# A change to a kernel

A Trainium2 kernel in raw Bass for eight cores. Each change is traced through the code before it is run; then its result is given, and at the end why.

## The inputs

From the reference program:

~~~python
kernel_name = 'mk_seq_postln_d1_jaxref_2048_b321e4'
~~~

The reference program's inputs, by name, type and shape, before any split over the cores:

~~~text
L0_attn_hidden_states: float32 [8, 2048, 2048]
L0_attn_q_a_w: float32 [1536, 2048]
L0_attn_q_a_ln_w: float32 [1536]
L0_attn_q_b_w: float32 [3072, 1536]
L0_attn_kv_a_w: float32 [576, 2048]
L0_attn_kv_a_ln_w: float32 [512]
L0_attn_kv_b_w: float32 [4096, 512]
L0_attn_o_w: float32 [2048, 2048]
L0_ffn_gate_w: float32 [5632, 2048]
L0_ffn_up_w: float32 [5632, 2048]
L0_ffn_down_w: float32 [2048, 5632]
L0_ffn_gate_s: float32 [5632]
L0_ffn_up_s: float32 [5632]
L0_ffn_down_s: float32 [2048]
~~~

## The kernel

This version passes the check below. Parts that the changes do not touch are left out, as marked.

~~~python
import numpy as np
from contextlib import ExitStack
import concourse.bass as bass
import concourse.mybir as mybir
from concourse.bass_utils import run_bass_kernel_spmd
F32 = mybir.dt.float32
BF16 = mybir.dt.bfloat16
AX = mybir.AxisListType.X
AF = mybir.ActivationFunctionType
ALU = mybir.AluOpType
D = 2048
H = 16
NOPE, ROPE, VD = 128, 64, 128
QHD = NOPE + ROPE
QL = 1536
LAT = 512
KVA = LAT + ROPE
# ... lines 18 to 20 left out
DC = D // 128
QLC = QL // 128
LATC = LAT // 128
IC = INTER // 128
HALF = IC // 2
NEG = -1.0e30
def after(eng, sem, count):
    if count > 0:
        eng.wait_ge(sem, count)
def open_sems(nc, es, names):
    return [es.enter_context(nc.semaphore(n)) for n in names.split()]
def latent(nc, io, T, S):
    NP = S // 512
    NX = 7
    NR = 3
# ... lines 36 to 48 stand in the diff
        cRotT = sb("cRotT", [128, 128])
        rot32 = sb("rot32", [128, 128], F32)
        ones = sb("ones32", [128, 128], F32)
        rbc = sb("rbc", [128, S], F32)
        kcos = sb("kcos", [64, 512], F32)
        ksin = sb("ksin", [64, 512], F32)
# ... lines 55 to 58 left out
        rc = sb("rc", [128, 512], F32)
        P = [es.enter_context(nc.psum_tensor(f"pL{b}", [128, 512], F32)) for b in range(8)]
        pC, pK, pS, pQ = P[0:4], P[4], P[5], P[6:8]
        t1, t2 = sq, [accC, accQ]
        raw = [kraw[:].bitcast(BF16)[:, i * 512:(i + 1) * 512] for i in range(2)]
        w_in = open_sems(nc, es, " ".join(f"l_w{j}" for j in range(LATC + 1 + QLC)))
        x_in = open_sems(nc, es, " ".join(f"l_x{j}" for j in range(NX)))
        qb_in = open_sems(nc, es, " ".join(f"l_qb{j}" for j in range(NR)))
        (consts, casts, kc_in, init, xquad, c_mm, k_mm, q_mm, sumc_mm, rot_mm, sumq_mm, sqc, accc, sqq, accq, rqa_ok,
         msc, rootc, rc_ok, c_out, kraw_ok, kr1, kr2, kpe_ok, msq, rootq, rbc_ok, prod, q_out, raw_ok, qrot, r1, r2,
         r3) = open_sems(
# ... lines 70 to 76 left out
        with nc.Block(no_gpsimd_drain=True) as blk:
            @blk.gpsimd
            def _(gp):
# ... lines 80 to 108 left out
            def _(sp):
                sp.dma_start(out=qln[:], in_=io["qaln_cols"]).then_inc(consts, 16)
                sp.dma_start(out=kln[:], in_=io["kvln_cols"]).then_inc(consts, 16)
                sp.dma_start(out=rot32[:], in_=io["rotT"]).then_inc(consts, 16)
                for t in range(NP):
                    after(sp, kpe_ok, t)
                    sp.dma_start(out=kcos[:], in_=io["cos_fm2"][0:64, t * 512:(t + 1) * 512]).then_inc(kc_in, 16)
                    sp.dma_start(out=ksin[:], in_=io["sin_fm2"][0:64, t * 512:(t + 1) * 512]).then_inc(kc_in, 16)
            @blk.tensor
            def _(pe):
                def group(t, ps, w, width, done, last=False):
                    for d in range(DC):
# ... lines 121 to 123 left out
                        mm = pe.matmul(ps, w[:, d * width:(d + 1) * width], xq[n % NX][:, (d % 4) * 512:(d % 4 + 1) * 512],
# ... lines 125 to 166 left out
                for m, (n, ch, piece) in enumerate(items):
# ... lines 168 to 172 left out
                    for k in range(QLC):
                        mm = pe.matmul(pC[m % 4][:], qbw[n % NR][:, k * 128:(k + 1) * 128],
# ... lines 175 to 183 left out
            def _(act):
                act.wait_ge(consts, 48)
                for t in range(NP):
                    for j in range(LATC):
                        act.wait_ge(c_mm, LATC * t + j + 1)
                        if j == 0:
                            after(act, sumc_mm, t)
                            dst = accC
                        else:
                            dst = sq[j % 2]
# ... lines 194 to 201 left out
                    for j in range(QLC):
# ... lines 203 to 207 left out
                        if j == 0:
                            after(act, sumq_mm, t)
                            dst = accQ
                        else:
                            dst = sq[j % 2]
# ... lines 213 to 222 left out
                for m, (n, ch, piece) in enumerate(items):
                    if ch >= 16:
# ... lines 225 to 227 left out
                        act.activation(raw[r % 2], pC[m % 4][:], AF.Copy).then_inc(raw_ok, 1)
            @blk.vector
            def _(dve):
                dve.memset(ones[:], 1.0).then_inc(init, 1)
                dve.memset(kraw[64:128, :], 0.0).then_inc(init, 1)
                dve.memset(kpe_lo[64:128, :], 0.0).then_inc(init, 1)
                dve.wait_ge(consts, 48)
                def norm_q(t):
                    piece = rbc[:, t * 512:(t + 1) * 512]
                    dve.wait_ge(sumq_mm, t + 1)
                    dve.tensor_scalar(piece, pS[:], QHD / QL, EPS_RMS * QHD,
                                      op0=ALU.mult, op1=ALU.add).then_inc(msq, 1)
                    dve.wait_ge(rootq, t + 1)
                    dve.reciprocal(piece, piece).then_inc(rbc_ok, 1)
                for t in range(NP):
                    tok = slice(t * 512, (t + 1) * 512)
                    for j in range(LATC):
                        if t > 0 and j == 0:
                            norm_q(t - 1)
                        dve.wait_ge(sqc, LATC * t + j + 1)
                        if j > 0:
                            after(dve, accc, (LATC - 1) * t + j - 1)
# ... lines 250 to 252 left out
                    for j in range(QLC):
                        m = QLC * t + j
                        if j == 1:
                            dve.wait_ge(sumc_mm, t + 1)
                            after(dve, c_out, LATC * t)
                            dve.tensor_scalar(rc[:], pS[:], 1.0 / LAT, EPS_RMS,
                                              op0=ALU.mult, op1=ALU.add).then_inc(msc, 1)
                            dve.wait_ge(rootc, t + 1)
# ... lines 261 to 268 stand in the diff
                            dve.tensor_add(accQ[:], accQ[:], sq[j % 2][:]).then_inc(accq, 1)
                        if j == 3:
                            dve.wait_ge(rot_mm, t + 1)
                            dve.tensor_mul(kcos[:], pK[0:64, :], kcos[:]).then_inc(kr1, 1)
                            dve.tensor_mul(ksin[:], pS[0:64, :], ksin[:]).then_inc(kr2, 1)
                            dve.wait_ge(kr1, t + 1)
                            dve.wait_ge(kr2, t + 1)
                            dve.tensor_add(kpe_lo[0:64, tok], kcos[:], ksin[:]).then_inc(kpe_ok, 1)
                def finish_rope(m):
                    _, ch, piece = items[m]
                    r = pe_count(m)
                    tok = slice(piece * 512, (piece + 1) * 512)
                    dve.wait_ge(qrot, r + 1)
                    dve.tensor_mul(t2[r % 2][:], pK[:], sinf[:, tok]).then_inc(r2, 1)
# ... lines 283 to 289 stand in the diff
                    if m == 0:
                        norm_q(NP - 1)
# ... lines 292 to 298 stand in the diff
                        dve.tensor_mul(t1[pe_count(m) % 2][:], pC[m % 4][:], cosf[:, tok]).then_inc(q_out, 1)
                    if m > 0 and items[m - 1][1] >= 16:
                        dve.wait_ge(q_out, m)
                        finish_rope(m - 1)
                dve.wait_ge(q_out, len(items))
# ... lines 304 to 525 stand in the diff
        def sb(name, shape, dt=BF16):
            return es.enter_context(nc.sbuf_tensor(name, list(shape), dt))
        ow = sb("ow_bf", [128, DC * D])
        x2 = sb("x2", [128, D], F32)
        x1tm = [sb(f"x1tm{i}", [128, D]) for i in range(2)]
# ... lines 531 to 533 left out
        pOP = es.enter_context(nc.psum_tensor("pOP", [128, D], F32))
        pTR = es.enter_context(nc.psum_tensor("pTR4", [128, 512], F32))
        stage, stats, cI, OX = T["stage"], T["stats"], T["cI"], T["OX"]
        (st0, st1, cast, own0, own1, own_cast, x_in0, x_in1, prod, resid, sums, negmean, mean, square, var, recip,
         root, applied, xpose, xevict, x1_st0, x1_st1) = open_sems(
            nc, es, "a4_st0 a4_st1 a4_cast a4_own0 a4_own1 a4_own_cast a4_x_in0 a4_x_in1 a4_prod a4_resid a4_sums"
            " a4_negmean a4_mean a4_square a4_var a4_recip a4_root a4_applied a4_xpose a4_xevict a4_x1_st0 a4_x1_st1")
        x1_st = [x1_st0, x1_st1]
        landed, own_landed, x_in = [st0, st1], [own0, own1], [x_in0, x_in1]
        with nc.Block(no_gpsimd_drain=True) as blk:
            @blk.sync
            def _(sp):
                n = 0
                for d in range(0, DC, 2):
                    for c in range(0, D, 512):
                        after(sp, cast, n - 1)
                        sp.dma_start(out=stage[n % 2][:], in_=io["ow_l"][d][:, c:c + 512]).then_inc(landed[n % 2], 16)
                        n += 1
            @blk.gpsimd
            def _(gp):
                def store(t):
                    gp.wait_ge(applied, t + 1)
                    gp.dma_start(out=T["x1_rows"][t * 128:(t + 1) * 128, :],
                                 in_=x1tm[t % 2][:]).then_inc(x1_st[t % 2], 16)
                for t in range(TC):
                    after(gp, resid, t - 1)
                    gp.dma_start(out=xst[t % 2][:], in_=io["x"][t * 128:(t + 1) * 128, :]).then_inc(x_in[t % 2], 16)
                    if t > 0:
                        store(t - 1)
                store(TC - 1)
                for par in range(2):
                    gp.wait_ge(x1_st[par], 16 * (TC // 2))
            @blk.tensor
            def _(pe):
                def transposes(t):
                    pe.wait_ge(applied, t + 1)
                    for d4 in range(4):
                        after(pe, xevict, 4 * t + d4)
                        for dd in range(4):
                            c = (d4 * 4 + dd) * 128
                            mm = pe.matmul(pTR[:, dd * 128:(dd + 1) * 128], x1tm[t % 2][:, c:c + 128], cI[:],
                                           start=True, stop=True)
                        mm.then_inc(xpose, 1)
                for t in range(TC):
                    after(pe, resid, t)
                    for hv in range(DC):
# ... lines 580 to 584 left out
                        for j in range(4):
                            mm = pe.matmul(pOP[:, j * 512:(j + 1) * 512],
# ... lines 587 to 594 left out
            def _(act):
                m = 0
                for d in range(1, DC, 2):
                    for c in range(0, D, 1024):
                        after(act, own_cast, m - 1)
                        act.dma_start(out=own[m % 2][:], in_=io["ow_l"][d][:, c:c + 1024]).then_inc(own_landed[m % 2], 16)
                        act.wait_ge(own_landed[m % 2], 16 * (m // 2 + 1))
                        act.copy(ow[:, d * D + c:d * D + c + 1024], own[m % 2][:]).then_inc(own_cast, 1)
                        m += 1
                for t in range(TC):
                    act.wait_ge(negmean, t + 1)
                    act.wait_ge(resid, t + 1)
                    after(act, root, t)
                    act.activation(junk[:], x2[:], AF.Square, bias=stats[:, 11:12],
                                   accum_out=stats[:, 12:13]).then_inc(square, 1)
                    act.wait_ge(recip, t + 1)
                    act.activation(stats[:, 13:14], stats[:, 13:14], AF.Sqrt).then_inc(root, 1)
# ... lines 612 to 649 left out
def ffn(nc, io, T, S, out_hbm):
    NG = 2
    GT = S // NG
    TB = GT // 128
    HT = GT // 2
    DP = D // 512
    QT = IC // 4
    R = 6
    PG = 2 * IC + DP * QT
    with ExitStack() as es:
        def sb(name, shape, dt=BF16):
            return es.enter_context(nc.sbuf_tensor(name, list(shape), dt))
        h_fm = sb("h_fm", [128, IC * GT])
        ring = [sb(f"fw{i}", [128, D]) for i in range(R)]
# ... lines 664 to 672 left out
        P = [es.enter_context(nc.psum_tensor(f"pF{b}", [128, 512], F32)) for b in range(8)]
        OX = T["OX"]
# ... lines 675 to 690 left out
        with nc.Block(no_gpsimd_drain=True) as blk:
            @blk.gpsimd
            def _(gp):
                for n in range(NG * PG):
                    m = n - R
                    if m >= 0:
                        grp, i = m // PG, m % PG
                        if i < 2 * IC:
                            gp.wait_ge(gate_mm if i % 2 == 0 else up_mm, 2 * (grp * IC + i // 2) + 2)
                        else:
                            dp, q = (i - 2 * IC) // QT, (i - 2 * IC) % QT
                            if q == QT - 1:
                                gp.wait_ge(down_mm, TB * (grp * DP + dp + 1))
                            else:
                                gp.wait_ge(down_q, (grp * DP + dp) * (QT - 1) + q + 1)
                    i = n % PG
                    if i < 2 * IC:
                        src = io["gate_l"][i // 2] if i % 2 == 0 else io["up_l"][i // 2]
                    else:
                        src = io["down_q"][i - 2 * IC]
                    gp.dma_start(out=ring[n % R][:], in_=src).then_inc(slots[n % R], 16)
# ... lines 712 to 750 left out
            def _(pe):
                def take_tile(n):
                    pe.wait_ge(slots[n % R], 16 * (n // R + 1))
                for grp in range(NG):
# ... lines 755 to 771 left out
                    for dp in range(DP):
                        for q in range(QT):
                            n = grp * PG + 2 * IC + dp * QT + q
                            take_tile(n)
                            for hf in range(2):
                                for i4 in range(4):
                                    ii = 4 * q + i4
                                    for tc in range(4 * hf, 4 * hf + 4):
# ... lines 780 to 783 left out
                                        mm = pe.matmul(P[tc][:], h_fm[:, ii * GT + tc * 128:ii * GT + (tc + 1) * 128],
# ... lines 785 to 791 left out
            def _(act):
                act.wait_ge(scales, 48)
                for grp in range(NG):
                    for ii in range(IC):
                        for half in range(2):
                            m = 2 * (grp * IC + ii) + half
                            act.wait_ge(gate_mm, m + 1)
                            after(act, hdn, m - 1)
                            act.activation(sil[half][:], P[4 * (ii % 2) + half][:], AF.Silu,
                                           scale=gates[:, ii:ii + 1]).then_inc(silu, 1)
                    act.wait_ge(var_ok, grp + 1)
                    act.activation(rstd[:], rstd[:], AF.Sqrt).then_inc(root, 1)
                act.wait_ge(nmr_ok, NG)
                act.wait_ge(rstd_ok, NG)
                for tc in range(1, TB, 2):
                    row = OXf[:, tc * D:(tc + 1) * D]
                    act.activation(row, row, AF.Identity, bias=nmr[:, tc:tc + 1],
                                   scale=rstd[:, tc:tc + 1]).then_inc(row_act, 1)
                    act.wait_ge(row_act, tc // 2 + 1)
                    act.dma_start(out=out_hbm[GT + tc * 128:GT + (tc + 1) * 128, :], in_=row).then_inc(stored_act, 16)
                act.wait_ge(stored_act, 16 * (TB // 2))
            @blk.vector
            def _(dve):
                dve.wait_ge(scales, 48)
                for grp in range(NG):
# ... lines 817 to 831 left out
                    for dp in range(DP):
# ... lines 833 to 835 left out
                        for tc in range(TB):
                            dve.wait_ge(down_mm, e + tc + 1)
                            dve.tensor_tensor(piece(grp, dp, tc), P[tc][:], dsb[:, dp * 512:(dp + 1) * 512],
                                              ALU.mult).then_inc(evict, 1)
# ... lines 840 to 844 left out
                        for tc in range(TB):
                            dve.wait_ge(added, e + tc + 1)
                            s = (tc * DP + dp) * 6
                            dve.bn_stats(bst[:, s:s + 6], piece(grp, dp, tc)).then_inc(stat, 1)
                    dve.wait_ge(stat, TB * DP * (grp + 1))
# ... lines 850 to 855 left out
                    dve.tensor_scalar(rstd[:], var, 1.0, EPS_LN, op0=ALU.mult, op1=ALU.add).then_inc(var_ok, 1)
                    dve.wait_ge(root, grp + 1)
                    dve.reciprocal(rstd[:], rstd[:]).then_inc(rstd_ok, 1)
                    dve.wait_ge(rstd_ok, grp + 1)
                    dve.scalar_tensor_tensor(nmr[:], mean, -1.0, rstd[:], op0=ALU.mult,
                                             op1=ALU.mult).then_inc(nmr_ok, 1)
                for tc in range(0, TB, 2):
                    row = OXf[:, tc * D:(tc + 1) * D]
                    dve.tensor_scalar(row, row, mv[:, 2 * tc:2 * tc + 1], rstd[:, tc:tc + 1],
                                      op0=ALU.subtract, op1=ALU.mult).then_inc(row_ok, 1)
def build_program(S=2048):
    assert S % 512 == 0
    nc = bass.Bass("TRN2", target_bir_lowering=False)
# ... lines 869 to 875 stand in the diff
        "cos_fm2": [128, S], "sin_fm2": [128, S],
    }
    io = {k: nc.dram_tensor(k, s, F32, kind="ExternalInput").ap() for k, s in shapes.items()}
    out_hbm = nc.dram_tensor("out", [S, D], F32, kind="ExternalOutput").ap()
    with ExitStack() as es:
        def sb(stack, name, shape, dt=BF16, **kw):
            return stack.enter_context(nc.sbuf_tensor(name, list(shape), dt, **kw))
        T = {"x1_rows": nc.dram_tensor("x1_rows", [S, D], BF16).ap(),
             "x2_rows": nc.dram_tensor("x2_rows", [S // 2, D], F32).ap()}
        T["cI"] = sb(es, "cI", [128, 128])
        T["cMask"] = sb(es, "cMask", [128, 128])
# ... lines 887 to 907 stand in the diff
    qb = inputs["L0_attn_q_b_w"]
    kvb = inputs["L0_attn_kv_b_w"]
    gate_w = inputs["L0_ffn_gate_w"]
    up_w = inputs["L0_ffn_up_w"]
    down_w = inputs["L0_ffn_down_w"]
    o_w = inputs["L0_attn_o_w"]
    d = {}
    d["qa_t"] = ac(inputs["L0_attn_q_a_w"].reshape(QLC, 128, DC, 128).transpose(0, 3, 2, 1).reshape(QLC, 128, D))
    kva = inputs["L0_attn_kv_a_w"]
    d["kva_t"] = ac(kva[:LAT].reshape(LATC, 128, DC, 128).transpose(0, 3, 2, 1).reshape(LATC, 128, D))
    d["kpe_t"] = ac(kva[LAT:].reshape(ROPE, DC, 128).transpose(2, 1, 0).reshape(128, DC * ROPE))
    nope = [qb[h * QHD:h * QHD + NOPE] for h in range(H)]
    rope = [np.concatenate([qb[h * QHD + NOPE:(h + 1) * QHD] for h in (p, p + H // 2)], 0) for p in range(H // 2)]
    d["qb_t"] = ac(np.stack(nope + rope).reshape(24, 128, QLC, 128).transpose(0, 3, 2, 1).reshape(24, 128, QL))
    kk = np.stack([kvb[h * 256:h * 256 + 128] for h in range(H)], 0)
# ... lines 923 to 930 stand in the diff
    d["up_l"] = ac(up_w.reshape(IC, 128, DC, 128).transpose(0, 3, 2, 1)
                   .reshape(IC, 128, D))
    d["down_q"] = ac(down_w.T.reshape(IC // 4, 4, 128, 4, 512).transpose(3, 0, 2, 1, 4)
                     .reshape(IC, 128, D))
    d["qaln_cols"] = ac(inputs["L0_attn_q_a_ln_w"].reshape(QLC, 128).T)
    d["kvln_cols"] = ac(inputs["L0_attn_kv_a_ln_w"].reshape(LATC, 128).T)
    d["gates_c"] = ac(inputs["L0_ffn_gate_s"].reshape(IC, 128).T)
    d["ups_c"] = ac(inputs["L0_ffn_up_s"].reshape(IC, 128).T)
    d["downs_b"] = ac(np.broadcast_to(inputs["L0_ffn_down_s"][None, :], (128, D)))
# ... lines 940 to 963 left out
def kernel(**inputs):
    x = np.asarray(inputs["L0_attn_hidden_states"])
    B, S, _ = x.shape
# ... lines 967 to 978 left out
~~~

## The check

Each version is built for the chip and then run in the instruction-level simulator with its race detector on. The run must end, and the outputs must be finite and agree with the reference within bounds. A version can fail by a data race, a semaphore race, a deadlock, NaN or inf, wrong values, a read of memory that it has not written, or a refusal by the build. The simulator fills memory that was never written with NaN and refuses most reads of bytes that still belong to an earlier tile.

## Change 1, to the kernel above

~~~diff
--- before.py
+++ after.py
@@ -36,13 +36,14 @@
     with ExitStack() as es:
         def sb(name, shape, dt=BF16):
             return es.enter_context(nc.sbuf_tensor(name, list(shape), dt))
-        Q_all, rqa, c_fm, kpe_lo, cI, cMask = T["Q_all"], T["rqa_fm"], T["c_fm"], T["kpe_lo"], T["cI"], T["cMask"]
+        OX, Qp, c_fm, kpe_lo, cI, cMask = T["OX"], T["Qp"], T["c_fm"], T["kpe_lo"], T["cI"], T["cMask"]
+        rqa = sb("rqa_fm", [128, QLC * S])
         qln, kln = T["qln_c"], T["kln_c"]
-        qa_w = [Q_all[:, j * D:(j + 1) * D] for j in range(QLC)]
-        kv_w = [Q_all[:, (QLC + j) * D:(QLC + j + 1) * D] for j in range(LATC)]
-        pe_w = Q_all[:, (QLC + LATC) * D:(QLC + LATC) * D + DC * ROPE]
-        x0 = (QLC + LATC) * D + DC * ROPE
-        xq = [Q_all[:, x0 + i * 2048:x0 + (i + 1) * 2048] for i in range(NX)]
+        qa_w = [OX[:, j * D:(j + 1) * D] for j in range(QLC)]
+        kv_w = [OX[:, (QLC + j) * D:(QLC + j + 1) * D] for j in range(LATC)]
+        pe_w = Qp[:, 0:DC * ROPE]
+        x0 = DC * ROPE
+        xq = [Qp[:, x0 + i * 2048:x0 + (i + 1) * 2048] for i in range(NX)]
         qbw = [sb(f"qbw{i}", [128, QL]) for i in range(NR)]
         cosf = sb("cosf", [128, S])
         sinf = sb("sinf", [128, S])
@@ -261,8 +262,9 @@
                             dve.reciprocal(rc[:], rc[:]).then_inc(rc_ok, 1)
                             dve.wait_ge(rc_ok, t + 1)
                             for l in range(LATC):
-                                dve.tensor_mul(c_fm[:, l * S + t * 512:l * S + (t + 1) * 512], pC[l][:],
-                                               rc[:]).then_inc(c_out, 1)
+                                dve.scalar_tensor_tensor(c_fm[:, l * S + t * 512:l * S + (t + 1) * 512], pC[l][:],
+                                                         kln[:, l:l + 1], rc[:], op0=ALU.mult,
+                                                         op1=ALU.mult).then_inc(c_out, 1)
                         dve.wait_ge(sqq, m + 1)
                         if j > 0:
                             after(dve, accq, (QLC - 1) * t + j - 1)
@@ -283,7 +285,8 @@
                     dve.wait_ge(r2, r + 1)
                     dve.tensor_add(t2[r % 2][:], t2[r % 2][:], t1[r % 2][:]).then_inc(r3, 1)
                     dve.wait_ge(r3, r + 1)
-                    dve.tensor_mul(Q_all[:, ch * S + piece * 512:ch * S + (piece + 1) * 512], t2[r % 2][:], rbc[:, tok])
+                    dve.tensor_mul(Qp[:, (ch - 16) * S + piece * 512:(ch - 16) * S + (piece + 1) * 512], t2[r % 2][:],
+                                   rbc[:, tok])
                 dve.wait_ge(casts, 80)
                 for m, (n, ch, piece) in enumerate(items):
                     tok = slice(piece * 512, (piece + 1) * 512)
@@ -292,7 +295,7 @@
                         dve.wait_ge(rbc_ok, NP)
                     dve.wait_ge(prod, m + 1)
                     if ch < 16:
-                        dve.tensor_mul(Q_all[:, ch * S + piece * 512:ch * S + (piece + 1) * 512], pC[m % 4][:],
+                        dve.tensor_mul(OX[:, ch * S + piece * 512:ch * S + (piece + 1) * 512], pC[m % 4][:],
                                        rbc[:, tok]).then_inc(q_out, 1)
                     else:
                         dve.wait_ge(raw_ok, pe_count(m) + 1)
@@ -304,222 +307,264 @@
                 finish_rope(len(items) - 1)
 def attention(nc, io, T, S):
     TC, NP = S // 128, S // 512
+    NE, ND = 4, 4
+    ROWS = H * TC
     with ExitStack() as es:
         def sb(name, shape, dt=BF16):
             return es.enter_context(nc.sbuf_tensor(name, list(shape), dt))
         def ps(name, shape):
             return es.enter_context(nc.psum_tensor(name, list(shape), F32))
-        kfm = sb("kfm", [128, S])
-        vtm = sb("vtm", [128, S])
-        kvw = [sb(f"kvw3_{i}", [128, LAT]) for i in range(3)]
-        Ebuf = [sb(f"Ebuf{i}", [128, S]) for i in range(2)]
-        PTsb = [sb(f"PTsb{i}", [128, 512]) for i in range(2)]
-        Dg = [sb(f"Dg{i}", [128, 128]) for i in range(2)]
-        pPT = [ps("pPT0", [128, 512]), ps("pPT1", [128, 512])]
-        pS = ps("pS", [128, S])
-        pX = ps("pX", [128, 512])
-        pO = ps("pO", [128, 512])
-        ring = [(pS, r * 512) for r in range(NP)] + [(pX, 0)]
-        NR = len(ring)
-        stage, stats, cI, cMask, kln = T["stage"], T["stats"], T["cI"], T["cMask"], T["kln_c"]
-        c_fm, kpe, Q_all, OX = T["c_fm"], T["kpe_lo"], T["Q_all"], T["OX"]
-        (st0, st1, kvcast, kprod, k_out, vprod, v_out, score, mx, negmax, expd, rowsum, rsum, diag, ptr, pt_out,
-         pv, o_out, kpe_mv, kpe_hi) = open_sems(
-            nc, es, "a3_st0 a3_st1 a3_kvcast a3_kprod a3_k_out a3_vprod a3_v_out a3_score a3_mx a3_negmax"
-            " a3_expd a3_rowsum a3_rsum a3_diag a3_ptr a3_pt_out a3_pv a3_o_out a3_kpe_mv a3_kpe_hi")
-        landed = [st0, st1]
+        kfm = [sb(f"kfm{i}", [128, S]) for i in range(2)]
+        vt = [sb(f"vt{i}", [128, TC * 256]) for i in range(2)]
+        kw = [sb(f"kw{i}", [128, LAT]) for i in range(2)]
+        vw = [sb(f"vw{i}", [128, LATC * 256]) for i in range(2)]
+        E = [sb(f"E{i}", [128, S]) for i in range(NE)]
+        PT = [sb(f"PT{i}", [128, TC * 512]) for i in range(2)]
+        Dg = [sb(f"Dg{i}", [128, 128]) for i in range(ND)]
+        stat = sb("astat", [128, 4 * 8], F32)
+        pD = [ps(f"pD{i}", [128, 1024]) for i in range(3)]
+        pM = [ps(f"pM{i}", [128, 512]) for i in range(2)]
+        cI, cMask, c_fm, OX, Qp = T["cI"], T["cMask"], T["c_fm"], T["OX"], T["Qp"]
+        kpe = [T["kpe_lo"], sb("kpe_hi", [128, S])]
+        kw_in = open_sems(nc, es, "a_kw0 a_kw1")
+        vw_in = open_sems(nc, es, "a_vw0 a_vw1")
+        (score, mx, negmax, expd, summed, rsum, diag, turned, t_act, t_dve, kprod, k_out, vprod, v_out, pv, o_out,
+         khi_in, khi_zero) = open_sems(
+            nc, es, "a_score a_mx a_negmax a_expd a_summed a_rsum a_diag a_turned a_t_act a_t_dve a_kprod a_k_out"
+            " a_vprod a_v_out a_pv a_o_out a_khi_in a_khi_zero")
+        nseg = [1 if qc < 8 else 2 for qc in range(TC)]
+        segs = [sum(nseg[:qc]) for qc in range(TC + 1)]
         ngr = [qc // 4 + 1 for qc in range(TC)]
-        first = [sum(ngr[:qc]) for qc in range(TC + 1)]
-        G = first[TC]
+        grs = [sum(ngr[:qc]) for qc in range(TC + 1)]
+        odd = [sum(n // 2 for n in ngr[:qc]) for qc in range(TC + 1)]
+        def seg0(r):
+            return (r // TC) * segs[TC] + segs[r % TC]
+        def gr0(r):
+            return (r // TC) * grs[TC] + grs[r % TC]
+        def dve0(r):
+            return (r // TC) * odd[TC] + odd[r % TC]
+        def act0(r):
+            return gr0(r) - dve0(r)
+        def longs(r):
+            return (r // TC) * 8 + max(0, r % TC - 8)
         def width(qc, g):
-            return min(512, (qc + 1) * 128 - g * 512)
+            return min(1024, (qc + 1) * 128 - g * 1024)
+        def keys_at(s):
+            h, i = s // TC + 1, s % TC
+            return [(h, (i - 2) // 4)] if h < H and i % 4 == 2 else []
+        def values_at(s):
+            first = (0, 1, 3, 4, 5, 7, 8, 9)
+            p, i = s // (2 * TC) + 1, s % (2 * TC)
+            return ([(0, first.index(s))] if s in first else []) + (
+                [(p, (i - 13) // 2)] if p < H // 2 and i in range(13, 29, 2) else [])
+        def block_at(s):
+            n = (s - 6) // 4
+            return n if s % 4 == 2 and 0 <= n < H * NP else None
+        SLOTS = 4 * (H * NP - 1) + 7
+        bank_of, b = {}, 0
+        for j in range(NP):
+            bank_of["k", 0, j] = j % 2
+        for s in range(SLOTS):
+            r = s - 2
+            units = [(r, g) for g in range(ngr[r % TC])] if 0 <= r < ROWS else []
+            units += [("k", *u) for u in keys_at(s)] + [("v", *u) for u in values_at(s)]
+            for u in units:
+                b = 1 if block_at(s) is not None else 1 - b
+                bank_of[u] = b
         with nc.Block(no_gpsimd_drain=True) as blk:
-            @blk.sync
-            def _(sp):
-                for h in range(H):
-                    for j, src in enumerate((io["kvbk_l"][h], io["kvbv_l"][h])):
-                        n = 2 * h + j
-                        after(sp, kvcast, 4 * (n - 1))
-                        sp.dma_start(out=stage[n % 2][:], in_=src).then_inc(landed[n % 2], 16)
             @blk.gpsimd
             def _(gp):
-                gp.wait_ge(score, 8 * G)
-                gp.dma_start(out=kpe[64:128, :], in_=kpe[0:64, :]).then_inc(kpe_mv, 16)
+                gp.dma_start(out=kpe[1][64:128, :], in_=kpe[0][0:64, :]).then_inc(khi_in, 16)
+                for p in range(H // 2):
+                    for h in (2 * p, 2 * p + 1):
+                        after(gp, kprod, NP * (h - 1))
+                        gp.dma_start(out=kw[h % 2][:], in_=io["kvbk_l"][h]).then_inc(kw_in[h % 2], 16)
+                        if h % 2 == 0:
+                            after(gp, vprod, 8 * (p - 1))
+                            gp.dma_start(out=vw[p % 2][:], in_=io["kvbv_p"][p]).then_inc(vw_in[p % 2], 16)
+                gp.wait_ge(khi_in, 16)
             @blk.tensor
             def _(pe):
-                bank = [None, None]
+                freed = [None, None]
                 def take_bank(b):
-                    if bank[b] is not None:
-                        pe.wait_ge(bank[b][0], bank[b][1])
-                def keys(h):
-                    w = kvw[(2 * h) % 3]
-                    pe.wait_ge(kvcast, 8 * h + 4)
-                    for piece in range(NP):
-                        b = piece % 2
-                        take_bank(b)
+                    if freed[b] is not None:
+                        pe.wait_ge(*freed[b])
+                    return b
+                def keys(h, j):
+                    b = take_bank(bank_of["k", h, j])
+                    pe.wait_ge(kw_in[h % 2], 16 * (h // 2 + 1))
+                    for l in range(LATC):
+                        mm = pe.matmul(pM[b][:], kw[h % 2][:, l * 128:(l + 1) * 128],
+                                       c_fm[:, l * S + j * 512:l * S + (j + 1) * 512],
+                                       start=(l == 0), stop=(l == LATC - 1))
+                    mm.then_inc(kprod, 1)
+                    freed[b] = (k_out, h * NP + j + 1)
+                def values(p, j):
+                    b = take_bank(bank_of["v", p, j])
+                    pe.wait_ge(vw_in[p % 2], 16 * (p // 2 + 1))
+                    for t in (2 * j, 2 * j + 1):
                         for l in range(LATC):
-                            mm = pe.matmul(pPT[b][:], w[:, l * 128:(l + 1) * 128],
-                                           c_fm[:, l * S + piece * 512:l * S + (piece + 1) * 512],
+                            mm = pe.matmul(pM[b][:, (t % 2) * 256:(t % 2 + 1) * 256],
+                                           c_fm[:, l * S + t * 128:l * S + (t + 1) * 128],
+                                           vw[p % 2][:, l * 256:(l + 1) * 256],
                                            start=(l == 0), stop=(l == LATC - 1))
-                        mm.then_inc(kprod, 1)
-                        bank[b] = (k_out, h * NP + piece + 1)
-                def values(h):
-                    w = kvw[(2 * h + 1) % 3]
-                    pe.wait_ge(kvcast, 8 * h + 8)
-                    for t in range(TC):
-                        b = t % 2
-                        take_bank(b)
-                        for l in range(LATC):
-                            mm = pe.matmul(pPT[b][:, 0:128], c_fm[:, l * S + t * 128:l * S + (t + 1) * 128],
-                                           w[:, l * 128:(l + 1) * 128], start=(l == 0), stop=(l == LATC - 1))
-                        mm.then_inc(vprod, 1)
-                        bank[b] = (v_out, h * TC + t + 1)
-                def scores(h, qc):
-                    pch = 16 + h % 8
-                    if h == 8 and qc == 0:
-                        pe.wait_ge(kpe_hi, 1)
-                    for g in range(ngr[qc]):
-                        n, i = width(qc, g), h * G + first[qc] + g
-                        rt, off = ring[i % NR]
-                        pe.wait_ge(k_out, h * NP + g + 1)
-                        after(pe, expd, i - NR + 1)
-                        pe.matmul(rt[:, off:off + n], Q_all[:, h * S + qc * 128:h * S + (qc + 1) * 128],
-                                  kfm[:, g * 512:g * 512 + n], start=True, stop=False)
-                        if g == ngr[qc] - 1:
-                            m = off + (qc % 4) * 128
-                            pe.matmul(rt[:, m:m + 128], cI[:], cMask[:], start=False, stop=False)
-                        pe.matmul(rt[:, off:off + n], Q_all[:, pch * S + qc * 128:pch * S + (qc + 1) * 128],
-                                  kpe[:, g * 512:g * 512 + n], start=False, stop=True).then_inc(score, 1)
-                def weigh(h, qc):
-                    for b0 in range(ngr[qc]):
-                        i, sl = h * G + first[qc] + b0, b0 % 2
-                        kts = range(4 * b0, min(4 * b0 + 4, qc + 1))
-                        pe.wait_ge(diag, h * TC + qc + 1)
-                        take_bank(sl)
-                        for bb, kt in enumerate(kts):
-                            mm = pe.matmul(pPT[sl][:, bb * 128:(bb + 1) * 128],
-                                           Ebuf[qc % 2][:, kt * 128:(kt + 1) * 128], Dg[qc % 2][:],
-                                           start=True, stop=True)
-                        mm.then_inc(ptr, 1)
-                        bank[sl] = (pt_out, i + 1)
-                        if b0 > 0:
-                            apply(h, qc, b0 - 1)
-                    apply(h, qc, ngr[qc] - 1)
-                def apply(h, qc, b0):
-                    i, sl = h * G + first[qc] + b0, b0 % 2
-                    pe.wait_ge(pt_out, i + 1)
-                    if b0 == 0:
-                        pe.wait_ge(v_out, (h + 1) * TC)
-                        after(pe, o_out, h * TC + qc)
-                    kts = range(4 * b0, min(4 * b0 + 4, qc + 1))
-                    for bb, kt in enumerate(kts):
-                        mm = pe.matmul(pO[:, 0:128], vtm[:, kt * 128:(kt + 1) * 128],
-                                       PTsb[sl][:, bb * 128:(bb + 1) * 128],
-                                       start=(kt == 0), stop=(kt == qc))
-                    mm.then_inc(pv, 1)
-                keys(0)
-                values(0)
-                for h in range(H):
-                    for qc in range(TC + 2):
-                        if qc < TC:
-                            scores(h, qc)
-                        if qc >= 2:
-                            weigh(h, qc - 2)
-                        if qc == TC and h + 1 < H:
-                            keys(h + 1)
-                    if h + 1 < H:
-                        values(h + 1)
+                    mm.then_inc(vprod, 1)
+                    freed[b] = (v_out, p * 8 + j + 1)
+                def scores(r, g):
+                    h, qc = r // TC, r % TC
+                    if r >= ROWS or g >= nseg[qc]:
+                        return
+                    k, pch, i = kfm[h % 2], h % 8, seg0(r) + g
+                    if r == 8 * TC:
+                        pe.wait_ge(khi_in, 16)
+                        pe.wait_ge(khi_zero, 1)
+                    after(pe, expd, i - 2)
+                    for c in range(g * 1024, g * 1024 + width(qc, g), 512):
+                        n = min(512, (qc + 1) * 128 - c)
+                        bank = pD[i % 3][:, c - g * 1024:c - g * 1024 + n]
+                        pe.wait_ge(k_out, h * NP + c // 512 + 1)
+                        pe.matmul(bank, OX[:, h * S + qc * 128:h * S + (qc + 1) * 128], k[:, c:c + n],
+                                  start=True, stop=False)
+                        if c + n == (qc + 1) * 128:
+                            o = qc * 128 - g * 1024
+                            pe.matmul(pD[i % 3][:, o:o + 128], cI[:], cMask[:], start=False, stop=False)
+                        mm = pe.matmul(bank, Qp[:, pch * S + qc * 128:pch * S + (qc + 1) * 128],
+                                       kpe[h // 8][:, c:c + n], start=False, stop=True)
+                    mm.then_inc(score, 1)
+                def transposes(s, g):
+                    r = s - 2
+                    if not 0 <= r < ROWS or g >= ngr[r % TC]:
+                        return
+                    qc = r % TC
+                    b = take_bank(bank_of[r, g])
+                    pe.wait_ge(diag, r + 1)
+                    for kt in range(4 * g, min(4 * g + 4, qc + 1)):
+                        mm = pe.matmul(pM[b][:, (kt % 4) * 128:(kt % 4 + 1) * 128], E[r % NE][:, kt * 128:(kt + 1) * 128],
+                                       Dg[r % ND][:], start=True, stop=True)
+                    mm.then_inc(turned, 1)
+                    freed[b] = (t_dve, dve0(r) + g // 2 + 1) if g % 2 else (t_act, act0(r) + g // 2 + 1)
+                def apply(s, half):
+                    n = block_at(s)
+                    if n is None:
+                        return
+                    h, qb = n // NP, n % NP
+                    if half == 0:
+                        take_bank(0)
+                        pe.wait_ge(t_act, act0(4 * n + 4))
+                        after(pe, t_dve, dve0(4 * n + 4))
+                        pe.wait_ge(v_out, 8 * (h // 2) + 2 * qb + 2)
+                    last = 4 * qb + 3
+                    for kt in range(half * 2 * (qb + 1), (half + 1) * 2 * (qb + 1)):
+                        q0 = max(0, kt - 4 * qb) * 128
+                        v0 = kt * 256 + (h % 2) * 128
+                        mm = pe.matmul(pM[0][:, q0:512], vt[(h // 2) % 2][:, v0:v0 + 128],
+                                       PT[n % 2][:, kt * 512 + q0:(kt + 1) * 512], start=(kt == 0), stop=(kt == last))
+                    if half == 1:
+                        mm.then_inc(pv, 1)
+                        freed[0] = (o_out, n + 1)
+                for j in range(NP):
+                    keys(0, j)
+                for s in range(SLOTS):
+                    scores(s, 0)
+                    transposes(s, 0)
+                    apply(s, 0)
+                    transposes(s, 1)
+                    scores(s, 1)
+                    transposes(s, 2)
+                    apply(s, 1)
+                    transposes(s, 3)
+                    for h, j in keys_at(s):
+                        keys(h, j)
+                    for p, j in values_at(s):
+                        values(p, j)
+            @blk.scalar
+            def _(act):
+                def copy_turned(s, g):
+                    r = s - 2
+                    if not 0 <= r < ROWS or g >= ngr[r % TC]:
+                        return
+                    qc, n = r % TC, r // 4
+                    k = min(4, qc + 1 - 4 * g)
+                    act.wait_ge(turned, gr0(r) + g + 1)
+                    after(act, pv, n - 1)
+                    dst = PT[n % 2][:].rearrange("p (k q) -> p k q", q=512)
+                    act.copy(dst[:, 4 * g:4 * g + k, (qc % 4) * 128:(qc % 4 + 1) * 128],
+                             pM[bank_of[r, g]][:, 0:k * 128].rearrange("p (k q) -> p k q", q=128)).then_inc(t_act, 1)
+                for s in range(SLOTS):
+                    copy_turned(s, 0)
+                    if s < ROWS:
+                        qc, c0 = s % TC, 8 * (s % 4)
+                        act.wait_ge(negmax, s + 1)
+                        if s >= NE:
+                            act.wait_ge(turned, gr0(s - NE + 1))
+                        for g in range(nseg[qc]):
+                            i, n = seg0(s) + g, width(qc, g)
+                            act.activation(E[s % NE][:, g * 1024:g * 1024 + n], pD[i % 3][:, 0:n], AF.Exp,
+                                           bias=stat[:, c0 + 2:c0 + 3],
+                                           accum_out=stat[:, c0 + 3 + g:c0 + 4 + g]).then_inc(expd, 1)
+                    copy_turned(s, 2)
+                    if block_at(s) is not None:
+                        n = block_at(s)
+                        act.wait_ge(pv, n + 1)
+                        act.copy(OX[:, (n // NP) * S + (n % NP) * 512:(n // NP) * S + (n % NP + 1) * 512],
+                                 pM[0][:]).then_inc(o_out, 1)
+                    for p, j in values_at(s):
+                        act.wait_ge(vprod, 8 * p + j + 1)
+                        act.copy(vt[p % 2][:, j * 512:(j + 1) * 512], pM[bank_of["v", p, j]][:]).then_inc(v_out, 1)
             @blk.vector
             def _(dve):
-                def load_weights(n):
-                    h, j = n // 2, n % 2
-                    dve.wait_ge(landed[n % 2], 16 * (n // 2 + 1))
-                    if n >= 3:
-                        if j == 0:
-                            dve.wait_ge(vprod, (h - 1) * TC)
-                        else:
-                            dve.wait_ge(kprod, h * NP)
-                    for l in range(LATC):
-                        dve.tensor_scalar_mul(kvw[n % 3][:, l * 128:(l + 1) * 128],
-                                              stage[n % 2][:, l * 128:(l + 1) * 128],
-                                              kln[:, l:l + 1]).then_inc(kvcast, 1)
-                def keys(h):
-                    for piece in range(NP):
-                        dve.wait_ge(kprod, h * NP + piece + 1)
-                        dve.tensor_copy(kfm[:, piece * 512:(piece + 1) * 512], pPT[piece % 2][:]).then_inc(k_out, 1)
-                    if h + 1 < H:
-                        load_weights(2 * h + 2)
-                def values(h):
-                    for t in range(TC):
-                        dve.wait_ge(vprod, h * TC + t + 1)
-                        dve.tensor_copy(vtm[:, t * 128:(t + 1) * 128], pPT[t % 2][:, 0:128]).then_inc(v_out, 1)
-                    if h + 1 < H:
-                        load_weights(2 * h + 3)
-                load_weights(0)
-                load_weights(1)
-                keys(0)
-                values(0)
-                for h in range(H):
-                    if h == 8:
-                        dve.wait_ge(kpe_mv, 16)
-                        dve.memset(kpe[0:64, :], 0.0).then_inc(kpe_hi, 1)
-                    for qc in range(TC + 2):
-                        if qc == TC and h + 1 < H:
-                            keys(h + 1)
-                        if qc >= TC:
-                            continue
-                        par, c = 11 * (qc % 2), h * TC + qc
-                        after(dve, expd, h * G + first[qc - 1] if qc > 0 else h * G)
-                        for g in range(ngr[qc]):
-                            i = h * G + first[qc] + g
-                            rt, off = ring[i % NR]
-                            dve.wait_ge(score, i + 1)
-                            dve.reduce_max(stats[:, par + g:par + g + 1], rt[:, off:off + width(qc, g)],
-                                           axis=AX).then_inc(mx, 1)
-                        dve.wait_ge(mx, h * G + first[qc + 1])
-                        dve.reduce_max(stats[:, par + 4:par + 5], stats[:, par:par + ngr[qc]],
-                                       axis=AX, negate=True).then_inc(negmax, 1)
-                        dve.wait_ge(expd, h * G + first[qc + 1])
-                        dve.reduce_sum(stats[:, par + 9:par + 10], stats[:, par + 5:par + 5 + ngr[qc]],
-                                       axis=AX).then_inc(rowsum, 1)
-                        dve.wait_ge(rowsum, c + 1)
-                        dve.reciprocal(stats[:, par + 10:par + 11], stats[:, par + 9:par + 10]).then_inc(rsum, 1)
-                        dve.wait_ge(rsum, c + 1)
-                        if c >= 2:
-                            dve.wait_ge(ptr, h * G + first[qc - 1] if qc >= 2 else (h - 1) * G + first[TC - 1 + qc])
-                        dve.tensor_scalar_mul(Dg[qc % 2][:], cI[:], stats[:, par + 10:par + 11]).then_inc(diag, 1)
-                    if h + 1 < H:
-                        values(h + 1)
-            @blk.scalar
-            def _(act):
-                def weigh(h, qc):
-                    for b0 in range(ngr[qc]):
-                        i, sl = h * G + first[qc] + b0, b0 % 2
-                        n = 128 * (min(4 * b0 + 4, qc + 1) - 4 * b0)
-                        act.wait_ge(ptr, i + 1)
-                        if b0 >= 2:
-                            act.wait_ge(pv, i - 1)
-                        else:
-                            after(act, pv, h * G + first[qc])
-                        act.copy(PTsb[sl][:, 0:n], pPT[sl][:, 0:n]).then_inc(pt_out, 1)
-                    act.wait_ge(pv, h * G + first[qc + 1])
-                    act.copy(OX[:, h * S + qc * 128:h * S + (qc + 1) * 128], pO[:, 0:128]).then_inc(o_out, 1)
-                for h in range(H):
-                    for qc in range(TC + 2):
-                        if qc >= 2:
-                            weigh(h, qc - 2)
-                        if qc >= TC:
-                            continue
-                        par, c = 11 * (qc % 2), h * TC + qc
-                        if c >= 2:
-                            act.wait_ge(ptr, h * G + first[qc - 1] if qc >= 2 else (h - 1) * G + first[TC - 1 + qc])
-                        act.wait_ge(negmax, c + 1)
-                        for g in range(ngr[qc]):
-                            i, n = h * G + first[qc] + g, width(qc, g)
-                            rt, off = ring[i % NR]
-                            act.activation(Ebuf[qc % 2][:, g * 512:g * 512 + n], rt[:, off:off + n], AF.Exp,
-                                           bias=stats[:, par + 4:par + 5],
-                                           accum_out=stats[:, par + 5 + g:par + 6 + g]).then_inc(expd, 1)
+                def key_piece(h, j):
+                    dve.wait_ge(kprod, h * NP + j + 1)
+                    dve.tensor_copy(kfm[h % 2][:, j * 512:(j + 1) * 512], pM[bank_of["k", h, j]][:]).then_inc(k_out, 1)
+                def copy_turned(s, g):
+                    r = s - 2
+                    if not 0 <= r < ROWS or g >= ngr[r % TC]:
+                        return
+                    qc, n = r % TC, r // 4
+                    k = min(4, qc + 1 - 4 * g)
+                    dve.wait_ge(turned, gr0(r) + g + 1)
+                    after(dve, pv, n - 1)
+                    dst = PT[n % 2][:].rearrange("p (k q) -> p k q", q=512)
+                    dve.tensor_copy(dst[:, 4 * g:4 * g + k, (qc % 4) * 128:(qc % 4 + 1) * 128],
+                                    pM[bank_of[r, g]][:, 0:k * 128].rearrange("p (k q) -> p k q", q=128)).then_inc(t_dve, 1)
+                def row_max(r, g):
+                    if r >= ROWS or g >= nseg[r % TC]:
+                        return
+                    qc, c0 = r % TC, 8 * (r % 4)
+                    i, n = seg0(r) + g, width(qc, g)
+                    dve.wait_ge(score, i + 1)
+                    if nseg[qc] == 1:
+                        dve.reduce_max(stat[:, c0 + 2:c0 + 3], pD[i % 3][:, 0:n], axis=AX, negate=True).then_inc(negmax, 1)
+                        return
+                    dve.reduce_max(stat[:, c0 + g:c0 + g + 1], pD[i % 3][:, 0:n], axis=AX).then_inc(mx, 1)
+                    if g == 1:
+                        dve.wait_ge(mx, 2 * (longs(r) + 1))
+                        dve.reduce_max(stat[:, c0 + 2:c0 + 3], stat[:, c0:c0 + 2], axis=AX, negate=True).then_inc(negmax, 1)
+                def inverse_sum(r):
+                    if not 0 <= r < ROWS:
+                        return
+                    qc, c0 = r % TC, 8 * (r % 4)
+                    dve.wait_ge(expd, seg0(r) + nseg[qc])
+                    tot = stat[:, c0 + 3:c0 + 4]
+                    if nseg[qc] == 2:
+                        dve.tensor_add(tot, tot, stat[:, c0 + 4:c0 + 5]).then_inc(summed, 1)
+                        dve.wait_ge(summed, longs(r) + 1)
+                    dve.reciprocal(stat[:, c0 + 5:c0 + 6], tot).then_inc(rsum, 1)
+                    dve.wait_ge(rsum, r + 1)
+                    if r >= ND:
+                        dve.wait_ge(turned, gr0(r - ND + 1))
+                    dve.tensor_scalar_mul(Dg[r % ND][:], cI[:], stat[:, c0 + 5:c0 + 6]).then_inc(diag, 1)
+                dve.memset(kpe[1][0:64, :], 0.0).then_inc(khi_zero, 1)
+                for j in range(NP):
+                    key_piece(0, j)
+                for s in range(SLOTS):
+                    row_max(s, 0)
+                    copy_turned(s, 1)
+                    row_max(s, 1)
+                    inverse_sum(s - 1)
+                    copy_turned(s, 3)
+                    for h, j in keys_at(s):
+                        key_piece(h, j)
 def out_projection(nc, io, T, S):
     TC = S // 128
     with ExitStack() as es:
@@ -869,7 +914,7 @@
     shapes = {
         "x": [S, D], "xq": [S // 128, 128, D], "qa_t": [QLC, 128, D], "kva_t": [LATC, 128, D],
         "kpe_t": [128, DC * ROPE], "qb_t": [24, 128, QL],
-        "kvbk_l": [H, 128, LAT], "kvbv_l": [H, 128, LAT], "ow_l": [DC, 128, D],
+        "kvbk_l": [H, 128, LAT], "kvbv_p": [H // 2, 128, 2 * LAT], "ow_l": [DC, 128, D],
         "gate_l": [IC, 128, D], "up_l": [IC, 128, D], "down_q": [IC, 128, D], "qaln_cols": [128, QLC],
         "kvln_cols": [128, LATC], "gates_c": [128, IC], "ups_c": [128, IC], "downs_b": [128, D],
         "ident": [128, 128], "mask": [128, 128], "rotT": [128, 128],
@@ -887,21 +932,17 @@
         T["stats"] = sb(es, "stats", [128, 22], F32)
         T["qln_c"] = sb(es, "qln_c", [128, QLC], F32)
         T["kln_c"] = sb(es, "kln_c", [128, LATC], F32)
-        right = ExitStack()
+        T["OX"] = sb(es, "OX", [128, DC * S], side="right")
         with ExitStack() as phA:
             T["c_fm"] = sb(phA, "c_fm", [128, LATC * S])
             T["kpe_lo"] = sb(phA, "kpe_lo", [128, S])
-            T["Q_all"] = sb(phA, "Q_all", [128, 24 * S])
-            T["rqa_fm"] = sb(right, "rqa_fm", [128, QLC * S], side="right")
+            T["Qp"] = sb(phA, "Qp", [128, 8 * S])
             latent(nc, io, T, S)
-            right.close()
-            T["stage"] = [sb(phA, f"stage{i}", [128, 512], F32) for i in range(2)]
-            T["OX"] = sb(right, "OX", [128, DC * S], side="right")
             attention(nc, io, T, S)
-        T["stage"] = [sb(es, f"stage_o{i}", [128, 512], F32) for i in range(2)]
-        out_projection(nc, io, T, S)
+        with ExitStack() as phO:
+            T["stage"] = [sb(phO, f"stage{i}", [128, 512], F32) for i in range(2)]
+            out_projection(nc, io, T, S)
         ffn(nc, io, T, S, out_hbm)
-        right.close()
     return nc
 def _host_prep(inputs, S=2048):
     ac = np.ascontiguousarray
@@ -923,8 +964,8 @@
     vv = np.stack([kvb[h * 256 + 128:(h + 1) * 256] for h in range(H)], 0)
     d["kvbk_l"] = ac(kk.transpose(0, 2, 1).reshape(H, LATC, 128, 128)
                      .transpose(0, 2, 1, 3).reshape(H, 128, LAT))
-    d["kvbv_l"] = ac(vv.transpose(0, 2, 1).reshape(H, LATC, 128, 128)
-                     .transpose(0, 2, 1, 3).reshape(H, 128, LAT))
+    d["kvbv_p"] = ac(vv.transpose(0, 2, 1).reshape(H // 2, 2, LATC, 128, 128)
+                     .transpose(0, 3, 2, 1, 4).reshape(H // 2, 128, 2 * LAT))
     d["ow_l"] = ac(o_w.T.reshape(DC, 128, D))
     d["gate_l"] = ac(gate_w.reshape(IC, 128, DC, 128).transpose(0, 3, 2, 1)
                      .reshape(IC, 128, D))
~~~

### Trace

1. Hunks in order.
 - latent head: weights and `xq` move from `Q_all` to `OX` and `Qp`; `rqa` becomes local.
 - `c_fm` eviction: `scalar_tensor_tensor` with `kln[:, l:l + 1]`.
 - rope and nope outputs: written to `Qp` (index `ch - 16`) and `OX`.
 - attention: rewritten, with `pD` x3, `pM` x2, double `kfm`, `vt`, `kw`, `vw`, `PT`, four `E` and `Dg`, and all new semaphores.
 - build: `kvbv_p` shape; `OX` on the right for the whole program; `stage` in `phO`.
 - host: `kvbv_p` packs two heads.

2. Does the split of `Q_all` keep the latent overlaps? 12 + 4 weight tiles of 2048 fill `OX` (16·2048) exactly. In the old layout `pe_w` began at 16·2048 and `xq` 1024 later; in `Qp` they begin at 0 and 1024. `Qp` needs 1024 + 7·2048 = 15360 of 16384. Chunk `ch` 16 was old offset 16·S, now 0. Every overlap is the old one, byte for byte, so the waits still cover it.

3. New eviction: `pC[l]` is the only PSUM tensor input, `rc` is SBUF, `kln` a per-partition fp32 pointer. The Trainium skill's PSUM page allows one PSUM tensor input and does not count pointer scalars. `kln` is loaded under `consts`, and `dve.wait_ge(consts, 48)` covers all three loads. The norm weight leaves the kv weights, now cast by the gpsimd DMA, and enters `c_fm` once; both keys and values read `c_fm`. Values agree.

4. Space in attention, bytes per partition: `OX` 65536, `c_fm` 16384, `kpe_lo` 4096, `Qp` 32768; `kfm` 8192, `vt` 16384, `kw` 2048, `vw` 4096, `E` 16384, `PT` 32768, `Dg` 1024, `astat` 128, `kpe_hi` 4096. Total 203904, plus under 1 KiB of printed constants, against about 212992. PSUM: 3·2 + 2 = 8 banks. Latent keeps its total; out_projection and ffn do not grow.

5. Score ring. Segment i goes to `pD[i % 3]` after `expd` ≥ i-2, so segment i-3 has been exponentiated. That exp waited on `negmax`, so the DVE maximum also finished. `nseg` is 1 for qc 0 to 7 (width 1024 at qc=7) and 2 beyond. For qc=8, g=1: c=1024, n=128, offset 0, and the mask lands at 8·128-1024=0. For qc=15, chunk 1536 ends at 2048 and the mask offset is 896. Each 512 chunk opens with `start=True` in its own bank. `k_out` is awaited at `c // 512 + 1`.

6. Bank map against run order. PE issues T0, half apply, T1, T2, half apply, T3, keys, values; `bank_of` walks g ascending, then keys, then values, the same sequence. Does anything write bank 0 during an open apply? In a block slot `b = 1` for every unit, and block slots (s%4==2, s≥6) carry keys but no values: `first` lacks 2 and 6, later ones have odd i. `freed[0] = (o_out, n + 1)` holds the next user. Initial keys use j%2; slot 0's value takes bank 1 behind `k_out` 4.

7. Release counts. For row 15, ngr=4: even groups give `t_act` +1, +2; odd give `t_dve` +1, +2; `odd` sums n//2 and `act0` is the remainder. `apply` awaits `act0(4n+4)` and `dve0(4n+4)`: rows 4n..4n+3. For n=63, `act0(256)` is 16 full heads, which is reached.

8. Deadlock by slot. T0(s) needs `diag` of row s-2, made by `inverse_sum(s-1 - 1)` in DVE slot s-1. That slot needs only PE slot s-1 and exp of row s-2. ACT in slot s copies T0 first, then exp needs `row_max(s, 1)`, which follows DVE copy of T1; T1 precedes `scores(s, 1)` on PE. In block slot 22, T1 needs T0's ACT copy, which comes before the exp. T2 needs T1's DVE copy, free of `scores(s, 1)`'s maximum. T3 needs T2's ACT copy, behind exp(22), whose `scores(22, 1)` PE has already issued. Keys then need DVE copy 3, behind `inverse_sum(21)`, whose exp lies in slot 21. No cycle. At the tail, SLOTS=259, the last s is 258 and n=63; row 255 gets its inverse in slot 256 and turns in slot 257.

9. Buffer reuse. `E[s % 4]`: exp awaits `turned` ≥ `gr0(s - 3)`, all groups of row s-4. `Dg`: awaits `gr0(r - 3)`. `PT[n % 2]`: both copiers wait `pv` ≥ n-1, so block n-2 is finished. `kfm`: keys(2,0) comes at s=18, head 0's last scores at s=15; the DVE write follows `kprod` of the later matmul, and matmuls complete in order. `vt[0]`: p=2 starts at s=45 while block 7 (head 1) was applied at s=34, and the copy waits a later `vprod`. `kw[0]` for h=2 waits `kprod` 4; `vw[0]` for p=2 waits `vprod` 8. One DMA is in flight per semaphore, so a 16-step cannot be met by mixed increments.

10. `stat` columns, 8 per row mod 4. Row r+4's maximum in slot r+4 follows `inverse_sum(r)` in slot r+1, which waited that row's exps, so the bias read is over. ACT's sums for r+4 follow `negmax` r+5, after DVE consumed the old sums behind `summed` and `rsum`. Same-engine reads after writes are fenced by `mx` (2·(longs+1)), `summed`, `rsum`.

11. Unwritten bytes? For qb=1, kt=6, `q0` = 256, so columns of qc 6 and 7, both written. kt=0 opens with all 512 columns. `vt`: block 0 at s=6 needs `v_out` 2, supplied at slots 0 and 1; block 3 at s=18 needs 8, the last at slot 9. `kpe_hi`: halves come from the DMA and memset, awaited at r=128, where head 8 first uses it.

12. `OX` is both query and output. Is a query overwritten early? Block n writes head h, columns qb·512..+512, after `pv` ≥ n+1; only rows 4n..4n+3 read those columns, and their scores precede that matmul on PE. Other heads use other columns. Closed by `act.wait_ge(pv, n + 1)`.

13. Host packing: `(0, 3, 2, 1, 4)` gives lat, l, head, vd; hence l·256 + head·128, as `values` reads and `v0` selects. Rope pairs p and p+8 match `pch = h % 8` with `kpe[h // 8]`.

14. Weighing: no fault found. The riskiest access is the output written over queries in `OX`, closed by the `pv` wait; next is bank 0 in block slots, closed by `b = 1` and `o_out`. Left-out parts of ffn and the constants remain a small doubt. The forecast is that it passes.

Verdict before the run: it passes the check (chance of passing: 87 in 100).

### Result

The version passed the check. It also gave the right result on a Trainium2 chip.

## Why change 1 passed

A near version deadlocked:

~~~text
DeadlockException: Deadlock detected!
simulate(): machine quiescent with 5 timeline(s) still parked — deadlock:
  Core 0: PE waits for ACT, ACT waits for PE.
  Core 0: PE is stuck at I-4553 (EventSemaphore, just after kernel.py:442): a_v_out (Sem178) is 7 and must be >= 9. ACT I-12281 (TensorCopy, kernel.py:513) would add 1, but comes 1 instruction after I-12280, where ACT is stuck; 56 more instructions would add to it.
  Core 0: ACT is stuck at I-12280 (EventSemaphore, just before kernel.py:513): a_vprod (Sem177) is 8 and must be >= 9. PE I-4622 (Matmult, kernel.py:407) would add 1, but comes 69 instructions after I-4553, where PE is stuck; 55 more instructions would add to it.
[cut]
~~~

From that version to this one:

~~~diff
--- before.py
+++ after.py
@@ -354,8 +354,8 @@
             return [(h, (i - 2) // 4)] if h < H and i % 4 == 2 else []
         def values_at(s):
-            first = (0, 1, 3, 4, 5, 7, 8, 12)
+            first = (0, 1, 3, 4, 5, 7, 8, 9)
             p, i = s // (2 * TC) + 1, s % (2 * TC)
             return ([(0, first.index(s))] if s in first else []) + (
-                [(p, (i - 9) // 2)] if p < H // 2 and i in range(9, 25, 2) else [])
+                [(p, (i - 13) // 2)] if p < H // 2 and i in range(13, 29, 2) else [])
         def block_at(s):
             n = (s - 6) // 4
~~~

The easiest place to break is the numbering of value pieces. Both sides count in piece order: ACT runs `act.wait_ge(vprod, 8 * p + j + 1)`, and PE sets `freed[b] = (v_out, p * 8 + j + 1)`. This holds only if `values_at` hands out all eight pieces of pair 0 before any piece of pair 1.

Here `first = (0, 1, 3, 4, 5, 7, 8, 9)` puts piece (0, 7) in slot 9, and `i in range(13, 29, 2)` puts (1, 0) in slot 13. Pair 1 ends in slot 27 and pair 2 begins in slot 45, so the order holds from pair to pair.

The near version has 12 as the last entry and `range(9, 25, 2)`. Slot 9 then issues (1, 0) as the eighth piece, while (0, 7) waits for slot 12. `vprod` reaches 8, but ACT asks for 8·1 + 0 + 1 = 9, exactly as I-12280 reports. Its copy never runs, so `v_out` stays at 7. PE stops at I-4553 wanting `v_out` 9 before it reuses a bank; this is the wait in `take_bank`, since `apply` asks only for even counts of `v_out`. The `vprod` increment ACT needs, I-4622, lies 69 instructions past that point. The rule comes from the code; the message confirms it.

The trace in hindsight. The forecast was right, but the decisive order was never tested. Step 11 placed the last piece of pair 0 ("the last at slot 9") and step 9 began pair 2 at s=45; neither placed (1, 0) at slot 13, and step 8 left the `vprod` and `v_out` waits out of its deadlock walk.

Step 8 is false where it says "In block slot 22" and then "T3 needs T2's ACT copy": slot 22 turns row 20, qc=4, `ngr` 2, so it has only groups 0 and 1. Row 22 has qc=6 and `nseg` 1, so "`scores(22, 1)` PE has already issued" is also false: that call returns at once. "Keys then need DVE copy 3" is false for the same slot: with no T2 or T3, the keys wait for T1's DVE copy. Slot 30, row 28, is a block slot with four groups.

The pass settles the doubts over left-out constants and ffn in step 14.

To carry over. When a rescheduled multi-engine pipeline computes wait counts from a piece's index, list the slots in which the pieces are issued and check that this order equals the index order, above all where the last piece of one group meets the first of the next.
